# A change to a kernel

A Trainium2 kernel in raw Bass. Each change is traced through the code before it is run; then its result is given, and at the end why.

## The inputs

The reference program's inputs, by name, type and shape:

~~~text
L0_attn_x: float32 [2, 512, 512]
L0_attn_wq: float32 [512, 4096]
L0_attn_wk: float32 [512, 1024]
L0_attn_wv: float32 [512, 1024]
L0_attn_wo: float32 [4096, 512]
L0_ffn_gate_w: int32 [512, 1792]
L0_ffn_gate_z: int32 [4, 1792]
L0_ffn_gate_s: float32 [4, 1792]
L0_ffn_up_w: int32 [512, 1792]
L0_ffn_up_z: int32 [4, 1792]
L0_ffn_up_s: float32 [4, 1792]
L0_ffn_down_w: int32 [1792, 512]
L0_ffn_down_z: int32 [14, 512]
L0_ffn_down_s: float32 [14, 512]
~~~

## The kernel

This version passes the check below. Parts that the changes do not touch are left out, as marked.

~~~python
from contextlib import ExitStack
import numpy as np
import concourse.bass as bass
from concourse import mybir
F32 = mybir.dt.float32
F32R = mybir.dt.float32r
I32 = mybir.dt.int32
ALU = mybir.AluOpType
ACT = mybir.ActivationFunctionType
P = 128
BATCH, SEQ, HID = 2, 512, 512
TOK = BATCH * SEQ
KT = HID // P
TT = TOK // P
QB = SEQ // P
NKV, GQ = 8, 4
# ... lines 17 to 22 left out
def wait(eng, sem, count):
    if isinstance(count, int) and count <= 0:
        return
    eng.wait_ge(sem, count)
def three_passes(pe, out, stat, mov, first, last):
    pe.matmul(out, stat[1], mov[0], start=first, stop=False)
    pe.matmul(out, stat[0], mov[1], start=False, stop=False)
    return pe.matmul(out, stat[0], mov[0], start=False, stop=last)
class Shared:
    WORK = 11
    ROPE_AT = 5
    RING, DQ = 3, 2
    def __init__(self, nc, ctx):
        sb = lambda name, shape, dt=F32: ctx.enter_context(nc.sbuf_tensor(name, shape, dt))
        sem = lambda name: ctx.enter_context(nc.semaphore(name))
        self.ident = sb("ident_sb", [P, P])
        self.xt_hi = sb("xt_hi", [P, KT, TOK], F32R)
        self.xt_lo = sb("xt_lo", [P, KT, TOK], F32R)
        self.y = sb("y", [P, TT, HID])
# ... lines 42 to 58 stand in the diff
    def __init__(self, sh, weights):
        self.sh, self.weights = sh, weights
    @staticmethod
    def slot_of(kind, ii):
        return 4 + ii if kind == DOWN else 2 * ii + kind
    @staticmethod
    def index(n, at):
        return n * 6 + (4 + at)
    @staticmethod
    def ring_slot(at):
        return (4 + at) % Shared.RING
    def load(self, eng, n, at, kind, ii, pair):
        sh, s = self.sh, self.ring_slot(at)
        gate_w, gate_z, gate_s, up_w, up_z, up_s, down_w, down_z, down_s = self.weights
        to_w, to_z, to_s = sh.raw(s)
        wait(eng, sh.w_split, self.index(n, at) - sh.RING + 1)
        cols = bass.ds(pair * (2 * P) + ii * P, P)
        if kind == DOWN:
            row = bass.ds(pair * 2 + ii, 1)
            spread = lambda t: t[row, :].rearrange("a c -> (a c)").partition_broadcast(P)
            eng.dma_start(to_w, down_w[cols, :]).then_inc(sh.raw_in[s], 16)
            eng.dma_start(to_z, spread(down_z)).then_inc(sh.raw_in[s], 16)
            eng.dma_start(to_s, spread(down_s)).then_inc(sh.raw_in[s], 16)
        else:
            w, z, sc = (gate_w, gate_z, gate_s) if kind == GATE else (up_w, up_z, up_s)
            cut = lambda t: t.rearrange("p (k c) -> p k c", k=KT)
            eng.dma_start(cut(to_w), w[:, cols].rearrange("(k p) c -> p k c", p=P)).then_inc(sh.raw_in[s], 16)
            eng.dma_start(cut(to_z), z[:, cols].partition_broadcast(P)).then_inc(sh.raw_in[s], 16)
            eng.dma_start(cut(to_s), sc[:, cols].partition_broadcast(P)).then_inc(sh.raw_in[s], 16)
    def dequantise(self, dve, n, at):
        sh, s, q = self.sh, self.ring_slot(at), at % Shared.DQ
        k = self.index(n, at)
        w, z, sc = sh.raw(s)
        dve.wait_ge(sh.raw_in[s], (n * 2 + ((4 + at) // sh.RING + 1)) * 48)
        wait(dve, sh.w_split, k - sh.DQ + 1)
        dve.tensor_tensor(sh.dq(q), w, z, ALU.subtract).then_inc(sh.zero_off, 1)
        dve.wait_ge(sh.zero_off, k + 1)
        dve.tensor_tensor(sh.dq(q), sh.dq(q), sc, ALU.mult).then_inc(sh.scaled, 1)
    def target(self, kind, ii):
        flat = lambda w: w[:, self.slot_of(kind, ii), :, :].rearrange("p k c -> p (k c)")
        return flat(self.sh.w_hi), flat(self.sh.w_lo)
    def hi(self, act, n, at, kind, ii):
        act.wait_ge(self.sh.scaled, self.index(n, at) + 1)
        act.activation(self.target(kind, ii)[0], self.sh.dq(at % Shared.DQ), ACT.Copy).then_inc(self.sh.w_hi_done, 1)
    def lo(self, pool, n, at, kind, ii):
        hi, lo = self.target(kind, ii)
# ... lines 105 to 112 stand in the diff
        sil = sb("sil", [P, 2, 512])
        mid = sb("mid", [P, 2, 512])
        mid_hi = sb("mid_hi", [P, 2, TOK], F32R)
# ... lines 116 to 124 stand in the diff
        mid_split = sem("mid_split")
        down_ready = sem("down_ready")
        acc_done = sem("acc_done")
        res_in = sem("res_in")
        gate_done = sem("gate_done")
        gated = sem("gated")
        joined = sem("joined")
        stored = sem("stored")
        block = ctx.enter_context(nc.Block())
        def pieces(at0, at1):
            return [(at, *IN_BODY[at]) for at in range(at0, at1)]
# ... lines 136 to 141 left out
        def _(sp):
            def body(n, last):
                for at, kind, ii in pieces(0, 2 if last else 6):
                    fw.load(sp, n, at, kind, ii, n if at < 2 else n + 1)
            over_pairs(sp, body)
            sp.dma_start(res[:, :, :], x.rearrange("(t p) h -> p t h", p=P)).then_inc(res_in, 16)
            for t in range(TT):
                sp.wait_ge(joined, t + 1)
                sp.dma_start(out[t * P:(t + 1) * P, :], res[:, t, :]).then_inc(stored, 16)
            sp.wait_ge(stored, 16 * TT)
# ... lines 152 to 170 stand in the diff
                wait(pe, acc_done, n * TT + (t - 4 + 1))
                for ii in range(2):
                    last = three_passes(pe, ps_down[:, t % 4, :],
                                        (mid_hi[:, ii, t * P:(t + 1) * P], mid_lo[:, ii, t * P:(t + 1) * P]),
# ... lines 175 to 181 stand in the diff
            over_pairs(pe, body)
        @block.scalar
        def _(act):
            def silu(n, e):
# ... lines 186 to 192 stand in the diff
                wait(act, down_ready, n * TT)
                for at, kind, ii in pieces(0, 2):
                    fw.hi(act, n, at, kind, ii)
                for e in range(4):
                    silu(n, e)
                    if not last and e >= 2:
                        for at, kind, ii in pieces(2 * e - 2, 2 * e):
                            fw.hi(act, n, at, kind, ii)
            over_pairs(act, body)
            for t in range(TT):
                act.wait_ge(acc_done, TT * (PAIRS - 1) + t + 1)
                act.activation(acc[:, t, :], acc[:, t, :], ACT.Silu).then_inc(gate_done, 1)
        @block.gpsimd
        def _(pool):
            def split_mid(n, e):
                ii, hf = ORDER[e]
                pool.wait_ge(mid_hi_done, n * 4 + (e + 1))
                cols = slice(hf * 512, (hf + 1) * 512)
                pool.tensor_tensor(mid_lo[:, ii, cols], mid[:, e % 2, :], mid_hi[:, ii, cols].bitcast(F32),
                                   ALU.subtract).then_inc(mid_split, 1)
            def body(n, last):
                for at, kind, ii in pieces(0, 2):
                    fw.lo(pool, n, at, kind, ii)
                for e in range(4):
                    split_mid(n, e)
                    if not last and e >= 2:
                        for at, kind, ii in pieces(2 * e - 2, 2 * e):
                            fw.lo(pool, n, at, kind, ii)
            over_pairs(pool, body)
            for t in range(TT):
                pool.wait_ge(gate_done, t + 1)
                pool.tensor_tensor(acc[:, t, :], acc[:, t, :], sh.y[:, t, :], ALU.mult).then_inc(gated, 1)
        @block.vector
        def _(dve):
            def middle(n, e):
# ... lines 228 to 234 stand in the diff
                dve.wait_ge(gated, t + 1)
                dve.tensor_tensor(res[:, t, :], acc[:, t, :], res[:, t, :], ALU.add).then_inc(joined, 1)
            def body(n, last):
                for at in range(2):
                    fw.dequantise(dve, n, at)
                for e in range(4):
                    middle(n, e)
                    if not last and e >= 2:
                        for at in range(2 * e - 2, 2 * e):
                            fw.dequantise(dve, n, at)
                for t in range(TT):
                    dve.wait_ge(down_ready, n * TT + (t + 1))
                    if isinstance(n, int) and n == 0:
                        dve.tensor_copy(acc[:, t, :], ps_down[:, t % 4, :]).then_inc(acc_done, 1)
                    else:
                        dve.tensor_tensor(acc[:, t, :], ps_down[:, t % 4, :], acc[:, t, :], ALU.add).then_inc(acc_done, 1)
                    if last and t >= 2:
                        join(t - 2)
            over_pairs(dve, body)
# ... lines 254 to 260 stand in the diff
    ident, xt_hi, xt_lo, y, w_hi, w_lo = sh.ident, sh.xt_hi, sh.xt_lo, sh.y, sh.w_hi, sh.w_lo
    raw = [sh.work[:, s, :] for s in range(RING)]
# ... lines 263 to 268 stand in the diff
        cos = sb("cos", [P, SEQ])
        sin = sb("sin", [P, SEQ])
        mask = sb("mask_sb", [P, 2 * P])
        wo_hi = sb("wo_hi", [P, 2 * GQ * HID], F32R)
        wo_lo = sb("wo_lo", [P, 2 * GQ * HID], F32R)
        q_hi = sb("q_hi", [P, 2, GQ, SEQ], F32R)
        q_lo = sb("q_lo", [P, 2, GQ, SEQ], F32R)
        k_hi = sb("k_hi", [P, 2, P + SEQ], F32R)
        k_lo = sb("k_lo", [P, 2, P + SEQ], F32R)
        v_t = sb("v_t", [P, SEQ])
        v_hi = sb("v_hi", [P, 2, QB, P], F32R)
        v_lo = sb("v_lo", [P, 2, QB, P], F32R)
        probs = sb("probs", [P, GQ, 2 * P])
# ... lines 282 to 287 stand in the diff
        o_hi = sb("o_hi", [P, 2, GQ, P], F32R)
        o_lo = sb("o_lo", [P, 2, GQ, P], F32R)
# ... lines 290 to 296 stand in the diff
        ps_o = ps[:, 6, :]
        ps_y = ps[:, 7, :]
        x_in = [sem(f"x_in{t}") for t in range(TT)]
        ident_ld = sem("ident_ld")
        stat_done = sem("stat_done")
        var_done = sem("var_done")
        root_done = sem("root_done")
        newton = sem("newton")
        xn_done = sem("xn_done")
        turned = sem("turned")
# ... lines 307 to 312 stand in the diff
        w_hi_done = sem("w_hi_done")
        w_split = sem("w_split")
        proj_ready = sem("proj_ready")
        proj_drained = sem("proj_drained")
        v_hi_done = sem("v_hi_done")
        swapped = sem("swapped")
        sin_part = sem("sin_part")
# ... lines 320 to 323 left out
        shifted = sem("shifted")
# ... lines 325 to 336 left out
        block = ctx.enter_context(nc.Block())
        def over_heads(eng, body):
            body(0, False)
            with eng.Fori(1, NKV - 1) as g:
                body(g, False)
            body(NKV - 1, True)
        def load_weight(eng, g, p):
            s = p % RING
            wait(eng, w_split, g * NPIECE + (p - RING + 1))
            if p >= WO_:
# ... lines 347 to 353 stand in the diff
        def split_target(g, p):
            if p < WO_:
                flat = lambda w: w[:, p, :, :].rearrange("p k c -> p (k c)")
                return flat(w_hi), flat(w_lo)
            half = (g & 1) * (GQ * HID)
            at = bass.ds(half + (p - WO_) * HID, HID)
            return wo_hi[:, at], wo_lo[:, at]
        def weight_hi(act, g, p):
            act.wait_ge(raw_in[p % RING], g * 32 + (p // RING + 1) * 16)
            act.activation(split_target(g, p)[0], raw[p % RING][:, :], ACT.Copy).then_inc(w_hi_done, 1)
        def weight_lo(pool, g, p):
# ... lines 365 to 371 stand in the diff
        def _(sp):
            for t in range(0, TT, 2):
                sp.dma_start(xin[:, t, :], x[t * P:(t + 1) * P, :]).then_inc(x_in[t], 16)
            for p in range(2):
                load_weight(sp, 0, p)
            sp.dma_start(cos[:, :], cos_in).then_inc(table_in, 16)
            sp.dma_start(sin[:, :], sin_in).then_inc(table_in, 16)
            sp.dma_start(mask[:, :], mask_in).then_inc(table_in, 16)
            for p in range(2, NPIECE):
                load_weight(sp, 0, p)
            def body(g, last):
                if not last:
                    for p in range(NPIECE):
                        load_weight(sp, g + 1, p)
            over_heads(sp, body)
            sp.wait_ge(w_split, NKV * NPIECE)
            sp.wait_ge(rope_split, UNITS * 5)
            for at, (kind, ii) in enumerate(AHEAD):
                fw.load(sp, 0, at - 4, kind, ii, 0)
# ... lines 391 to 410 stand in the diff
                for h in range(GQ):
                    wait(pe, rope_split, unit * 5 + (h + 2))
                    q = [t[:, b, h, j * P:(j + 1) * P] for t in (q_hi, q_lo)]
                    k = [t[:, b, j * P:(j + 2) * P] for t in (k_hi, k_lo)]
                    last = three_passes(pe, ps_score[:, h, :], q, k, True, True)
                    if h % 2:
                        last.then_inc(scores_ready, 1)
            def turn_probs(n, j):
                wait(pe, pt_split, n)
                for h in range(GQ):
                    pe.wait_ge(probs_ready, n * GQ + (h + 1))
                    for w in range(0 if j else 1, 2):
                        last = pe.transpose(ps_pt[:, w, h * P:(h + 1) * P], probs[:, h, w * P:(w + 1) * P], ident[:, :])
# ... lines 424 to 430 stand in the diff
                    v = [t[:, b, j - 1 + w, :] for t in (v_hi, v_lo)]
                    last = three_passes(pe, ps_o[:, :], v, (pt_hi[:, w, :], pt_lo[:, w, :]), w == windows[0], w == 1)
                last.then_inc(o_ready, 1)
            def project_out(g, b, j):
                if (b, j) == (0, 0):
                    if isinstance(g, int) and g == 0:
                        return
                    owner = g + 1
                else:
                    owner = g
                    wait(pe, w_split, g * NPIECE + NPIECE)
                n = g * 8 + (4 * b + j)
                pe.wait_ge(o_split, n)
                wait(pe, y_added, n - 1)
                par = (j - 1) % 2
                for h in range(GQ):
                    last = three_passes(pe, ps_y[:, :], (o_hi[:, par, h, :], o_lo[:, par, h, :]),
                                        split_target(owner, WO_ + h), h == 0, h == GQ - 1)
                last.then_inc(y_ready, 1)
            def turn_x(group):
                for t in range(group * GROUP, (group + 1) * GROUP):
                    pe.wait_ge(xn_done, t + 1)
# ... lines 453 to 463 stand in the diff
            scores(0, 0, 0, 0)
            pe.wait_ge(xt_done, TT)
            def body(g, last):
                for b in range(2):
                    unit = g * 2 + b
                    ahead = not (last and b == 1)
                    gn, un, bn = (g, g * 2 + 1, 1) if b == 0 else (g + 1, g * 2 + 2, 0)
                    def ahead_project(*ks):
                        if ahead:
                            for k in ks:
                                project(gn, un, bn, k)
                    for j in range(QB):
                        n = g * 8 + (4 * b + j)
                        if j == 0:
                            ahead_project(0)
# ... lines 479 to 501 stand in the diff
                return (k_hi[:, b, P:P + SEQ], k_lo[:, b, P:P + SEQ]) if i == 0 else (q_hi[:, b, i - 1, :], q_lo[:, b, i - 1, :])
            def hi_of_roped(unit, b, i):
# ... lines 504 to 511 stand in the diff
                for h in range(GQ):
                    act.wait_ge(shifted, n * GQ + (h + 1))
                    act.activation(probs[:, h, cols], probs[:, h, cols], ACT.Exp, scale=-1.0, bias=neg_max[:, h:h + 1],
                                   accum_out=total[:, h:h + 1]).then_inc(exp_done, 1)
            def hi_of_probs(n, j):
                act.wait_ge(pt_ready, n + 1)
                w = slice(0 if j else 1, 2)
                act.activation(pt_hi[:, w, :], ps_pt[:, w, :], ACT.Copy).then_inc(pt_hi_done, 1)
            def hi_of_o(n, j):
                act.wait_ge(o_ready, n + 1)
                act.activation(o_hi[:, j % 2, :, :], ps_o.rearrange("p (h c) -> p h c", h=GQ), ACT.Copy).then_inc(o_hi_done, 1)
            def root_of_var(group):
                cols = slice(group * GROUP, (group + 1) * GROUP)
                act.wait_ge(var_done, TT // 2 * (group + 1) + group + 1)
                act.activation(root[:, cols], var[:, cols], ACT.Sqrt).then_inc(root_done, 1)
            def hi_of_x(group):
                for t in range(group * GROUP, (group + 1) * GROUP):
                    act.wait_ge(turned, t + 1)
                    act.activation(xt_hi[:, :, t * P:(t + 1) * P],
                                   ps[:, t, :].rearrange("p (k c) -> p k c", k=KT), ACT.Copy).then_inc(xt_hi_done, 1)
            for t in range(1, TT, 2):
                act.dma_start(xin[:, t, :], x[t * P:(t + 1) * P, :]).then_inc(x_in[t], 16)
            act.dma_start(ident[:, :], ident_in).then_inc(ident_ld, 16)
            root_of_var(0)
            for p in range(2):
                weight_hi(act, 0, p)
            hi_of_x(0)
# ... lines 539 to 599 stand in the diff
                par = (5 * b + i) % 2
                pool.wait_ge(swapped, unit * 5 + (i + 1))
# ... lines 602 to 609 stand in the diff
                hi, lo = (k_hi[:, b, P:P + SEQ], k_lo[:, b, P:P + SEQ]) if i == 0 else (q_hi[:, b, i - 1, :], q_lo[:, b, i - 1, :])
                pool.tensor_tensor(lo, roped[:, (5 * b + i) % 2, :], hi.bitcast(F32), ALU.subtract).then_inc(rope_split, 1)
            for p in range(2):
                weight_lo(pool, 0, p)
            pool.wait_ge(table_in, 48)
            for p in range(2, 6):
                weight_lo(pool, 0, p)
# ... lines 617 to 624 stand in the diff
                for b in range(2):
# ... lines 626 to 647 stand in the diff
            for t in (k_hi, k_lo):
                dve.memset(t[:, :, 0:P].bitcast(F32), 0.0).then_inc(pad_done, 1)
            def statistics(tiles):
                for t in tiles:
                    dve.wait_ge(x_in[t], 16)
                    dve.bn_stats(stats[:, t, :], xin[:, t, :]).then_inc(stat_done, 1)
                    dve.wait_ge(stat_done, t + 1)
                    dve.bn_aggr(mv[:, t, :], stats[:, t, :]).then_inc(var_done, 1)
            def variance(group):
                c = slice(group * GROUP, (group + 1) * GROUP)
                dve.wait_ge(var_done, GROUP * (group + 1) + group)
                dve.tensor_scalar(var[:, c], mv[:, c, 1], EPS, None, ALU.add).then_inc(var_done, 1)
            def normed(group):
                c = slice(group * GROUP, (group + 1) * GROUP)
                done = 5 * group
                dve.wait_ge(root_done, group + 1)
                dve.reciprocal(r0[:, c], root[:, c]).then_inc(newton, 1)
                dve.wait_ge(newton, done + 1)
                dve.tensor_tensor(r2[:, c], r0[:, c], r0[:, c], ALU.mult).then_inc(newton, 1)
                dve.wait_ge(newton, done + 2)
                dve.tensor_tensor(corr[:, c], r2[:, c], var[:, c], ALU.mult).then_inc(newton, 1)
                dve.wait_ge(newton, done + 3)
                dve.tensor_scalar(r2[:, c], corr[:, c], -0.5, 1.5, ALU.mult, ALU.add).then_inc(newton, 1)
                dve.wait_ge(newton, done + 4)
                dve.tensor_tensor(rstd[:, c], r0[:, c], r2[:, c], ALU.mult).then_inc(newton, 1)
                dve.wait_ge(newton, done + 5)
                for t in range(group * GROUP, (group + 1) * GROUP):
                    dve.tensor_scalar(xin[:, t, :], xin[:, t, :], mv[:, t, 0:1], rstd[:, t:t + 1],
                                      ALU.subtract, ALU.mult).then_inc(xn_done, 1)
            def lo_of_x(group):
                for t in range(group * GROUP, (group + 1) * GROUP):
                    dve.wait_ge(xt_hi_done, t + 1)
# ... lines 680 to 696 stand in the diff
                for h in range(GQ):
                    if h % 2 == 0:
                        dve.wait_ge(scores_ready, n * 2 + (h // 2 + 1))
                        dve.memset(waited[:, h // 2:h // 2 + 1], 0.0).then_inc(bank_seen, 1)
                    dve.tensor_tensor_reduce(probs[:, h, cols], ps_score[:, h, cols], mask[:, cols], -SM_SCALE, 3.0e38,
                                             ALU.add, ALU.min, neg_max[:, h:h + 1]).then_inc(shifted, 1)
            def normalise(n, j):
                cols = slice(0 if j else P, 2 * P)
                dve.wait_ge(exp_done, n * GQ + GQ)
                dve.reciprocal(inv[:, :], total[:, :]).then_inc(inv_done, 1)
                dve.wait_ge(inv_done, n + 1)
                for h in range(GQ):
                    dve.tensor_scalar(probs[:, h, cols], probs[:, h, cols], inv[:, h:h + 1], None,
                                      ALU.mult).then_inc(probs_ready, 1)
            def lo_of_probs(n, j):
                dve.wait_ge(pt_hi_done, n + 1)
                w = slice(0 if j else 1, 2)
                dve.tensor_tensor(pt_lo[:, w, :], ps_pt[:, w, :], pt_hi[:, w, :].bitcast(F32), ALU.subtract).then_inc(pt_split, 1)
            def lo_of_o(n, j):
                dve.wait_ge(o_hi_done, n + 1)
                dve.tensor_tensor(o_lo[:, j % 2, :, :], ps_o.rearrange("p (h c) -> p h c", h=GQ),
                                  o_hi[:, j % 2, :, :].bitcast(F32), ALU.subtract).then_inc(o_split, 1)
            def add_y(g, b, j):
                if isinstance(g, int) and (g, b, j) == (0, 0, 0):
                    return
                tile = (4 * b + j - 1) % TT
                if isinstance(g, int) and (g, b, j) == (0, 0, 1):
                    dve.wait_ge(y_zeroed, 1)
                dve.wait_ge(y_ready, g * 8 + (4 * b + j))
                if isinstance(g, int) and g == 0 and tile < TT - 1:
                    dve.tensor_copy(y[:, tile, :], ps_y).then_inc(y_added, 1)
                else:
                    dve.tensor_tensor(y[:, tile, :], ps_y, y[:, tile, :], ALU.add).then_inc(y_added, 1)
            statistics(range(0, GROUP))
            variance(0)
# ... lines 732 to 749 stand in the diff
                for b in range(2):
                    ahead = not (last and b == 1)
                    un, bn = (g * 2 + 1, 1) if b == 0 else (g * 2 + 2, 0)
                    for j in range(QB):
# ... lines 754 to 784 stand in the diff
    with ExitStack() as ctx:
        sh = Shared(nc, ctx)
        x = a["L0_attn_x"].rearrange("b s h -> (b s) h")
        fw = FfnWeights(sh, [a[f"L0_ffn_{m}_{v}"] for m in ("gate", "up", "down") for v in "wzs"])
        attention_block(nc, sh, fw, x, a["L0_attn_wq"], a["L0_attn_wk"], a["L0_attn_wv"], a["L0_attn_wo"],
                        a["rope_cos"], a["rope_sin"], a["mask"], a["ident"])
        ffn_block(nc, sh, fw, x, out.rearrange("b s h -> (b s) h"))
def shape_constants():
# ... lines 793 to 795 left out
    cos, sin = np.cos(angle), np.sin(angle)
    q, c = np.arange(P)[:, None], np.arange(2 * P)[None, :]
    mask = np.where((c > q) & (c <= q + P), np.float32(0.0), np.float32(MASKED))
    return {
        "ident": np.eye(P, dtype=np.float32),
        "rope_cos": np.concatenate([cos, cos]),
# ... lines 802 to 804 left out
def kernel(**inputs):
# ... lines 806 to 810 left out
    aps = {name: nc.dram_tensor(name, a.shape, mybir.dt.from_np(a.dtype), kind="ExternalInput").ap()
           for name, a in arrays.items()}
    out = nc.dram_tensor("out", (BATCH, SEQ, HID), F32, kind="ExternalOutput").ap()
# ... lines 814 to 816 left out
~~~

## The check

Each version is built for the chip and then run in the instruction-level simulator with its race detector on. The run must end, and the outputs must be finite and agree with the reference within bounds. A version can fail by a data race, a semaphore race, a deadlock, NaN or inf, wrong values, a read of memory that it has not written, or a refusal by the build. The simulator fills memory that was never written with NaN and refuses most reads of bytes that still belong to an earlier tile. The race detector takes semaphore waits and drains, with what follows from them, as order. Queue order serves between TensorE's matmuls and transposes, except in the row-tile case below; on another engine it does not order a compute instruction's write after an earlier compute instruction's read, whatever the distance. It also counts as data races, when nothing orders them, two engines on one PSUM bank and 32-partition quadrant, reads included; two matmuls from different row tiles of one tiling mode into one bank and quadrant; and two Pool instructions in which different Q7 cores both read or both write the same 16 partitions, the cores being counted from each operand's start partition. A wait on an engine's compute instruction covers its earlier compute instructions. Most reads of SBUF or PSUM bytes last written under another tensor's name are refused, padding included.

## Change 1, to the kernel above

~~~diff
--- before.py
+++ after.py
@@ -42,17 +42,27 @@
         self.work = sb("work", [P, self.WORK, 512])
         self.w_hi = sb("w_hi", [P, 6, KT, P], F32R)
         self.w_lo = sb("w_lo", [P, 6, KT, P], F32R)
+        self.ps = ctx.enter_context(nc.psum_tensor("ps", [P, 8, 512], F32))
         self.raw_in = [sem(f"ffn_raw_in{s}") for s in range(self.RING)]
         self.zero_off = sem("zero_off")
         self.scaled = sem("scaled")
         self.w_hi_done = sem("ffn_w_hi_done")
         self.w_split = sem("ffn_w_split")
+        self.gu_ready = sem("gu_ready")
     def raw(self, s):
         w, z, sc = (self.work[:, 3 * s + i, :] for i in range(3))
         return w.bitcast(I32), z.bitcast(I32), sc
     def dq(self, q):
         return self.work[:, 3 * self.RING + q, :]
+    def gate_up(self, pe, e, kind):
+        ii, hf = ORDER[e]
+        s, cols = FfnWeights.slot_of(kind, ii), slice(hf * 512, (hf + 1) * 512)
+        for k in range(KT):
+            last = three_passes(pe, self.ps[:, 2 * (e % 2) + kind, :], (self.w_hi[:, s, k, :], self.w_lo[:, s, k, :]),
+                                (self.xt_hi[:, k, cols], self.xt_lo[:, k, cols]), k == 0, k == KT - 1)
+        last.then_inc(self.gu_ready, 1)
 GATE, UP, DOWN = 0, 1, 2
+ORDER = [(0, 0), (1, 0), (0, 1), (1, 1)]
 AHEAD = [(GATE, 0), (UP, 0), (GATE, 1), (UP, 1)]
 IN_BODY = [(DOWN, 0), (DOWN, 1)] + AHEAD
 class FfnWeights:
@@ -105,8 +115,7 @@
         pool.wait_ge(self.sh.w_hi_done, self.index(n, at) + 1)
         pool.tensor_tensor(lo, self.sh.dq(at % Shared.DQ), hi.bitcast(F32), ALU.subtract).then_inc(self.sh.w_split, 1)
 def ffn_block(nc, sh, fw, x, out):
-    ORDER = [(0, 0), (1, 0), (0, 1), (1, 1)]
-    xt_hi, xt_lo, w_hi, w_lo = sh.xt_hi, sh.xt_lo, sh.w_hi, sh.w_lo
+    gu_ready = sh.gu_ready
     with ExitStack() as ctx:
         sb = lambda name, shape, dt=F32: ctx.enter_context(nc.sbuf_tensor(name, shape, dt))
         sem = lambda name: ctx.enter_context(nc.semaphore(name))
@@ -116,9 +125,8 @@
         mid_lo = sb("mid_lo", [P, 2, TOK], F32R)
         acc = sb("ffn_acc", [P, TT, HID])
         res = sb("res", [P, TT, HID])
-        ps = ctx.enter_context(nc.psum_tensor("ffn_ps", [P, 8, 512], F32))
-        ps_gate, ps_up, ps_down = ps[:, 0:2, :], ps[:, 2:4, :], ps[:, 4:8, :]
-        gu_ready = sem("gu_ready")
+        ps = sh.ps
+        ps_down = ps[:, 4:8, :]
         silu_done = sem("silu_done")
         mid_done = sem("mid_done")
         mid_hi_done = sem("mid_hi_done")
@@ -152,19 +160,14 @@
         @block.tensor
         def _(pe):
             def gate_up(n, e):
-                ii, hf = ORDER[e]
-                for kind, bank in ((GATE, ps_gate), (UP, ps_up)):
+                ii = ORDER[e][0]
+                for kind in (GATE, UP):
                     wait(pe, sh.w_split, fw.index(n, 2 * ii + kind - 4) + 1)
                     if kind == GATE:
                         wait(pe, silu_done, n * 4 + (e - 1))
                     else:
                         wait(pe, mid_done, n * 4 + (e - 1))
-                    s = fw.slot_of(kind, ii)
-                    for k in range(KT):
-                        last = three_passes(pe, bank[:, e % 2, :], (w_hi[:, s, k, :], w_lo[:, s, k, :]),
-                                            (xt_hi[:, k, hf * 512:(hf + 1) * 512], xt_lo[:, k, hf * 512:(hf + 1) * 512]),
-                                            k == 0, k == KT - 1)
-                    last.then_inc(gu_ready, 1)
+                    sh.gate_up(pe, e, kind)
             def down(n, t):
                 pe.wait_ge(mid_split, n * 4 + (2 if t < TT // 2 else 4))
                 wait(pe, sh.w_split, fw.index(n, 0) + 2)
@@ -175,7 +178,7 @@
                                         fw.target(DOWN, ii), ii == 0, ii == 1)
                 last.then_inc(down_ready, 1)
             def body(n, last):
-                for e in range(4):
+                for e in range(2 if isinstance(n, int) and n == 0 else 0, 4):
                     gate_up(n, e)
                 for t in range(TT):
                     down(n, t)
@@ -186,7 +189,7 @@
                 ii, hf = ORDER[e]
                 act.wait_ge(gu_ready, n * 8 + (2 * e + 1))
                 wait(act, mid_done, n * 4 + (e - 1))
-                act.activation(sil[:, e % 2, :], ps_gate[:, e % 2, :], ACT.Silu).then_inc(silu_done, 1)
+                act.activation(sil[:, e % 2, :], ps[:, 2 * (e % 2) + GATE, :], ACT.Silu).then_inc(silu_done, 1)
                 act.wait_ge(mid_done, n * 4 + (e + 1))
                 act.activation(mid_hi[:, ii, hf * 512:(hf + 1) * 512], mid[:, e % 2, :], ACT.Copy).then_inc(mid_hi_done, 1)
             def body(n, last):
@@ -228,7 +231,7 @@
                 dve.wait_ge(gu_ready, n * 8 + (2 * e + 2))
                 dve.wait_ge(silu_done, n * 4 + (e + 1))
                 wait(dve, mid_split, n * 4 + (e - 1))
-                dve.tensor_tensor(mid[:, e % 2, :], sil[:, e % 2, :], ps_up[:, e % 2, :], ALU.mult).then_inc(mid_done, 1)
+                dve.tensor_tensor(mid[:, e % 2, :], sil[:, e % 2, :], ps[:, 2 * (e % 2) + UP, :], ALU.mult).then_inc(mid_done, 1)
             def join(t):
                 if t == 0:
                     dve.wait_ge(res_in, 16)
@@ -254,7 +257,7 @@
             for t in range(TT - 2, TT):
                 join(t)
 def attention_block(nc, sh, fw, x, wq, wk, wv, wo, cos_in, sin_in, mask_in, ident_in):
-    V_, K_, Q_, WO_ = 0, 1, 2, 6
+    K_, Q_, V_, WO_ = 0, 1, 5, 6
     NPIECE = 10
     RING = 5
     UNITS = NKV * BATCH
@@ -263,6 +266,7 @@
     swap, direct, roped = (sh.work[:, Shared.ROPE_AT + 2 * i:Shared.ROPE_AT + 2 * i + 2, :] for i in range(3))
     xin = y
     PROJ = 7
+    TURN = 6
     with ExitStack() as ctx:
         sb = lambda name, shape, dt=F32: ctx.enter_context(nc.sbuf_tensor(name, shape, dt))
         sem = lambda name: ctx.enter_context(nc.semaphore(name))
@@ -282,6 +286,7 @@
         neg_max = sb("neg_max", [P, GQ])
         total = sb("total", [P, GQ])
         waited = sb("waited", [P, 2])
+        preload = sb("preload", [P, 2])
         inv = sb("inv", [P, GQ])
         pt_hi = sb("pt_hi", [P, 2, GQ * P], F32R)
         pt_lo = sb("pt_lo", [P, 2, GQ * P], F32R)
@@ -290,7 +295,7 @@
         stats = sb("stats", [P, TT, 6])
         mv = sb("mv", [P, TT, 2])
         var, root, r0, r2, corr, rstd = (sb(name, [P, TT]) for name in ("var", "root", "r0", "r2", "corr", "rstd"))
-        ps = ctx.enter_context(nc.psum_tensor("att_ps", [P, 8, 512], F32))
+        ps = sh.ps
         ps_proj = ps[:, 0:2, :]
         ps_score = ps[:, 2:4, :].rearrange("p a (h c) -> p (a h) c", h=2)
         ps_pt = ps[:, 4:6, :]
@@ -307,6 +312,7 @@
         xt_hi_done = sem("xt_hi_done")
         xt_done = sem("xt_done")
         y_zeroed = sem("y_zeroed")
+        preloaded = sem("preloaded")
         table_in = sem("table_in")
         pad_done = sem("pad_done")
         raw_in = [sem(f"att_raw_in{s}") for s in range(RING)]
@@ -347,7 +353,7 @@
                 src = wo[bass.ds(g * (GQ * P) + (p - WO_) * P, P), :]
                 dst = raw[s][:, :]
             else:
-                w, col = ((wv, g * P), (wk, g * P))[p] if p < Q_ else (wq, g * (GQ * P) + (p - Q_) * P)
+                w, col = (wk, g * P) if p == K_ else (wv, g * P) if p == V_ else (wq, g * (GQ * P) + (p - Q_) * P)
                 src = w[:, bass.ds(col, P)].rearrange("(k p) c -> p k c", p=P)
                 dst = raw[s][:, :].rearrange("p (k c) -> p k c", k=KT)
             eng.dma_start(dst, src).then_inc(raw_in[s], 16)
@@ -365,7 +371,9 @@
             pool.wait_ge(w_hi_done, g * NPIECE + (p + 1))
             hi, lo = split_target(g, p)
             pool.tensor_tensor(lo, raw[p % RING][:, :], hi.bitcast(F32), ALU.subtract).then_inc(w_split, 1)
-        SPLIT_AT = {(0, 1): (0, 1), (0, 2): (2, 3), (0, 3): (4,), (1, 0): (5, 6), (1, 1): (7,), (1, 2): (8,), (1, 3): (9,)}
+        SPLIT_AT = {(0, 1): (0, 1), (0, 2): (2, 3), (0, 3): (4, 5), (1, 0): (6,), (1, 1): (7,), (1, 2): (8,), (1, 3): (9,)}
+        FFN_AT = ((0,), (1,), (2, 3), ())
+        bank = lambda b, k: ps_proj[:, (PROJ * b + k) % 2, :]
         GROUP = TT // 2
         POSITION = {0: 0, 1: 1, 2: 3, 3: 4, 4: 5, 5: 6}
         @block.sync
@@ -391,20 +399,19 @@
         @block.tensor
         def _(pe):
             def project(g, unit, b, k):
-                if k == 2:
+                if k == TURN:
                     return turn_v(unit, b)
-                p = k if k < 2 else k - 1
-                wait(pe, w_split, g * NPIECE + (p + 1))
+                wait(pe, w_split, g * NPIECE + (k + 1))
                 wait(pe, proj_drained, unit * PROJ + (k - 1))
                 for t in range(KT):
                     cols = slice(b * SEQ, (b + 1) * SEQ)
-                    last = three_passes(pe, ps_proj[:, (PROJ * b + k) % 2, :], (w_hi[:, p, t, :], w_lo[:, p, t, :]),
+                    last = three_passes(pe, bank(b, k), (w_hi[:, k, t, :], w_lo[:, k, t, :]),
                                         (xt_hi[:, t, cols], xt_lo[:, t, cols]), t == 0, t == KT - 1)
                 last.then_inc(proj_ready, 1)
             def turn_v(unit, b):
-                wait(pe, proj_drained, unit * PROJ + 1)
+                pe.wait_ge(proj_drained, unit * PROJ + TURN)
                 for t in range(QB):
-                    last = pe.transpose(ps_proj[:, (PROJ * b + 2) % 2, t * P:(t + 1) * P], v_t[:, t * P:(t + 1) * P], ident[:, :])
+                    last = pe.transpose(bank(b, TURN)[:, t * P:(t + 1) * P], v_t[:, t * P:(t + 1) * P], ident[:, :])
                 last.then_inc(proj_ready, 1)
             def scores(n, unit, b, j):
                 wait(pe, shifted, n * GQ)
@@ -424,7 +431,7 @@
                 last.then_inc(pt_ready, 1)
             def weigh_values(n, unit, b, j):
                 pe.wait_ge(pt_split, n + 1)
-                pe.wait_ge(proj_drained, unit * PROJ + 3)
+                pe.wait_ge(proj_drained, unit * PROJ + PROJ)
                 wait(pe, o_split, n)
                 windows = range(0 if j else 1, 2)
                 for w in windows:
@@ -453,11 +460,16 @@
                     for k in range(KT):
                         last = pe.transpose(ps[:, t, k * P:(k + 1) * P], xin[:, t, k * P:(k + 1) * P], ident[:, :])
                     last.then_inc(turned, 1)
+            def ffn_product(e, kind):
+                if e == 1:
+                    pe.wait_ge(shifted, UNITS * QB * GQ)
+                pe.wait_ge(sh.w_split, 2 * e + kind + 1)
+                sh.gate_up(pe, e, kind)
             pe.wait_ge(ident_ld, 16)
             turn_x(0)
             pe.wait_ge(xt_done, GROUP)
             for k in range(PROJ):
-                if k == 5:
+                if k == 3:
                     turn_x(1)
                 project(0, 0, 0, k)
             pe.wait_ge(pad_done, 2)
@@ -479,23 +491,28 @@
                         turn_probs(n, j)
                         if j < QB - 1:
                             scores(g * 8 + (4 * b + j + 1), unit, b, j + 1)
-                        ahead_project(*((1,), (2, 3), (5, 6), ())[j])
+                        ahead_project(*((1,), (2,), (4, 5), (6,))[j])
+                        if not ahead and j == 2:
+                            ffn_product(0, GATE)
+                        if not ahead and j == 3:
+                            ffn_product(1, GATE)
                         project_out(g, b, j)
                         if j == QB - 1 and ahead:
                             scores(g * 8 + (4 * b + j + 1), un, bn, 0)
                         weigh_values(n, unit, b, j)
                         if j == 1:
-                            ahead_project(4)
+                            ahead_project(3)
+                        if not ahead and j >= 2:
+                            ffn_product(j - 2, UP)
             over_heads(pe, body)
             project_out(NKV - 1, 1, QB)
         @block.scalar
         def _(act):
             def swap_halves(unit, b, i):
-                k = 1 if i == 0 else i + 2
                 par = (5 * b + i) % 2
-                act.wait_ge(proj_ready, unit * PROJ + (k + 1))
+                act.wait_ge(proj_ready, unit * PROJ + (i + 1))
                 wait(act, rope_sum, unit * 5 + (i - 1))
-                src = ps_proj[:, (PROJ * b + k) % 2, :]
+                src = bank(b, i)
                 act.activation(swap[0:P // 2, par, :], src[P // 2:P, :], ACT.Copy)
                 act.activation(swap[P // 2:P, par, :], src[0:P // 2, :], ACT.Copy).then_inc(swapped, 1)
             def rope_target(b, i):
@@ -504,8 +521,8 @@
                 act.wait_ge(rope_sum, unit * 5 + (i + 1))
                 act.activation(rope_target(b, i)[0], roped[:, (5 * b + i) % 2, :], ACT.Copy).then_inc(rope_hi, 1)
             def hi_of_v(unit, b):
-                act.wait_ge(proj_ready, unit * PROJ + 3)
-                act.activation(v_hi[:, b, :, :], ps_proj[:, (PROJ * b + 2) % 2, :].rearrange("p (t c) -> p t c", t=QB),
+                act.wait_ge(proj_ready, unit * PROJ + PROJ)
+                act.activation(v_hi[:, b, :, :], bank(b, TURN).rearrange("p (t c) -> p t c", t=QB),
                                ACT.Copy).then_inc(v_hi_done, 1)
             def exps(n, j):
                 cols = slice(0 if j else P, 2 * P)
@@ -539,61 +556,65 @@
             for p in range(2, 6):
                 weight_hi(act, 0, p)
             swap_halves(0, 0, 0)
-            hi_of_v(0, 0)
             hi_of_roped(0, 0, 0)
             swap_halves(0, 0, 1)
             root_of_var(1)
+            act.wait_ge(root_done, 2)
+            act.activation(preload[:, 0:1], root[:, 0:1], ACT.Exp).then_inc(preloaded, 1)
             hi_of_roped(0, 0, 1)
             swap_halves(0, 0, 2)
             hi_of_roped(0, 0, 2)
             hi_of_x(1)
             for i in range(3, 5):
                 swap_halves(0, 0, i)
+                for p in range(2 * i, 2 * i + 2):
+                    weight_hi(act, 0, p)
                 hi_of_roped(0, 0, i)
+            hi_of_v(0, 0)
             exps(0, 0)
-            for p in range(6, NPIECE):
-                weight_hi(act, 0, p)
             def body(g, last):
                 for b in range(2):
                     ahead = not (last and b == 1)
                     un, bn = (g * 2 + 1, 1) if b == 0 else (g * 2 + 2, 0)
                     for j in range(QB):
                         n = g * 8 + (4 * b + j)
+                        if ahead and j == 0:
+                            swap_halves(un, bn, 0)
                         hi_of_probs(n, j)
                         if ahead and j == 2:
-                            hi_of_roped(un, bn, 2)
+                            hi_of_roped(un, bn, 3)
+                        if ahead and j == 3:
+                            hi_of_v(un, bn)
                         if j < QB - 1:
                             exps(g * 8 + (4 * b + j + 1), j + 1)
                         elif ahead:
                             exps(g * 8 + (4 * b + j + 1), 0)
                         if ahead and j == 0:
-                            swap_halves(un, bn, 0)
-                        if ahead and j == 1:
-                            hi_of_v(un, bn)
+                            hi_of_roped(un, bn, 0)
                             swap_halves(un, bn, 1)
-                            hi_of_roped(un, bn, 1)
-                        if ahead and j == 2:
-                            swap_halves(un, bn, 3)
-                            swap_halves(un, bn, 4)
-                            hi_of_roped(un, bn, 3)
-                        hi_of_o(n, j)
-                        if ahead and j == 0:
-                            hi_of_roped(un, bn, 0)
                         if ahead and j == 1:
                             swap_halves(un, bn, 2)
                         if ahead and j == 2:
+                            swap_halves(un, bn, 4)
                             hi_of_roped(un, bn, 4)
+                        if not ahead:
+                            act.wait_ge(proj_ready, UNITS * PROJ)
+                            for at in FFN_AT[j]:
+                                fw.hi(act, 0, at - 4, *AHEAD[at])
+                        hi_of_o(n, j)
+                        if ahead and j < 2:
+                            hi_of_roped(un, bn, j + 1)
+                        if ahead and j == 1:
+                            swap_halves(un, bn, 3)
                         if not last:
                             for p in SPLIT_AT.get((b, j), ()):
                                 if p < WO_:
-                                    act.wait_ge(proj_ready, (g * 2 + 1) * PROJ + (POSITION[p] + 1))
+                                    act.wait_ge(proj_ready, (g * 2 + 1) * PROJ + (p + 1))
                                 else:
                                     wait(act, y_ready, g * 8)
                                 weight_hi(act, g + 1, p)
-                        elif b == 1:
-                            act.wait_ge(proj_ready, UNITS * PROJ)
-                            fw.hi(act, 0, j - 4, *AHEAD[j])
             over_heads(act, body)
+            act.activation(preload[:, 1:2], root[:, 0:1], ACT.Silu)
         @block.gpsimd
         def _(pool):
             def rotate(unit, b, i):
@@ -602,8 +623,7 @@
                 wait(pool, rope_split, unit * 5 + (i - 1))
                 pool.tensor_tensor(roped[:, par, :], swap[:, par, :], sin[:, :], ALU.mult).then_inc(sin_part, 1)
                 pool.wait_ge(sin_part, unit * 5 + (i + 1))
-                k = 1 if i == 0 else i + 2
-                pool.wait_ge(proj_drained, unit * PROJ + (k + 1))
+                pool.wait_ge(proj_drained, unit * PROJ + (i + 1))
                 pool.tensor_tensor(roped[:, par, :], roped[:, par, :], direct[:, par, :], ALU.add).then_inc(rope_sum, 1)
             def lo_of_roped(unit, b, i):
                 pool.wait_ge(rope_hi, unit * 5 + (i + 1))
@@ -617,8 +637,6 @@
             for i in range(5):
                 rotate(0, 0, i)
                 lo_of_roped(0, 0, i)
-            for p in range(6, NPIECE):
-                weight_lo(pool, 0, p)
             pool.wait_ge(turned, TT)
             pool.memset(y[:, TT - 1, :], 0.0).then_inc(y_zeroed, 1)
             def body(g, last):
@@ -626,22 +644,24 @@
                     ahead = not (last and b == 1)
                     un, bn = (g * 2 + 1, 1) if b == 0 else (g * 2 + 2, 0)
                     for j in range(QB):
+                        if ahead and j == 0:
+                            rotate(un, bn, 0)
+                            lo_of_roped(un, bn, 0)
                         if ahead and j < 2:
-                            rotate(un, bn, j)
-                            lo_of_roped(un, bn, j)
+                            rotate(un, bn, j + 1)
+                            lo_of_roped(un, bn, j + 1)
                         if ahead and j == 1:
-                            rotate(un, bn, 2)
+                            rotate(un, bn, 3)
                         if ahead and j == 2:
-                            lo_of_roped(un, bn, 2)
-                            rotate(un, bn, 3)
+                            lo_of_roped(un, bn, 3)
                             rotate(un, bn, 4)
-                            lo_of_roped(un, bn, 3)
                             lo_of_roped(un, bn, 4)
                         if not last:
                             for p in SPLIT_AT.get((b, j), ()):
                                 weight_lo(pool, g + 1, p)
-                        elif b == 1:
-                            fw.lo(pool, 0, j - 4, *AHEAD[j])
+                        if not ahead:
+                            for at in FFN_AT[j]:
+                                fw.lo(pool, 0, at - 4, *AHEAD[at])
             over_heads(pool, body)
         @block.vector
         def _(dve):
@@ -680,17 +700,16 @@
                     dve.tensor_tensor(xt_lo[:, :, t * P:(t + 1) * P], ps[:, t, :].rearrange("p (k c) -> p k c", k=KT),
                                       xt_hi[:, :, t * P:(t + 1) * P].bitcast(F32), ALU.subtract).then_inc(xt_done, 1)
             def drain_v(unit, b):
-                dve.wait_ge(proj_ready, unit * PROJ + 1)
-                dve.tensor_copy(v_t[:, :], ps_proj[:, (PROJ * b) % 2, :]).then_inc(proj_drained, 1)
+                dve.wait_ge(proj_ready, unit * PROJ + (V_ + 1))
+                dve.tensor_copy(v_t[:, :], bank(b, V_)).then_inc(proj_drained, 1)
             def lo_of_v(unit, b):
                 dve.wait_ge(v_hi_done, unit + 1)
-                dve.tensor_tensor(v_lo[:, b, :, :], ps_proj[:, (PROJ * b + 2) % 2, :].rearrange("p (t c) -> p t c", t=QB),
+                dve.tensor_tensor(v_lo[:, b, :, :], bank(b, TURN).rearrange("p (t c) -> p t c", t=QB),
                                   v_hi[:, b, :, :].bitcast(F32), ALU.subtract).then_inc(proj_drained, 1)
             def cos_part(unit, b, i):
-                k = 1 if i == 0 else i + 2
                 dve.wait_ge(swapped, unit * 5 + (i + 1))
                 wait(dve, rope_sum, unit * 5 + (i - 1))
-                dve.tensor_tensor(direct[:, (5 * b + i) % 2, :], ps_proj[:, (PROJ * b + k) % 2, :], cos[:, :],
+                dve.tensor_tensor(direct[:, (5 * b + i) % 2, :], bank(b, i), cos[:, :],
                                   ALU.mult).then_inc(proj_drained, 1)
             def mask_and_max(n, j):
                 cols = slice(0 if j else P, 2 * P)
@@ -732,18 +751,23 @@
             normed(0)
             lo_of_x(0)
             dve.wait_ge(table_in, 48)
-            drain_v(0, 0)
             statistics(range(GROUP, GROUP + 2))
             cos_part(0, 0, 0)
-            lo_of_v(0, 0)
             statistics(range(GROUP + 2, TT))
             variance(1)
             cos_part(0, 0, 1)
             normed(1)
             cos_part(0, 0, 2)
             lo_of_x(1)
-            for i in range(3, 5):
-                cos_part(0, 0, i)
+            cos_part(0, 0, 3)
+            dve.wait_ge(w_split, WO_)
+            for p in (6, 7):
+                weight_lo(dve, 0, p)
+            cos_part(0, 0, 4)
+            for p in (8, 9):
+                weight_lo(dve, 0, p)
+            drain_v(0, 0)
+            lo_of_v(0, 0)
             mask_and_max(0, 0)
             normalise(0, 0)
             def body(g, last):
@@ -754,31 +778,32 @@
                         n = g * 8 + (4 * b + j)
                         nxt = g * 8 + (4 * b + j + 1)
                         if ahead and j == 0:
-                            drain_v(un, bn)
+                            cos_part(un, bn, 0)
                         lo_of_probs(n, j)
+                        if ahead and j == 3:
+                            lo_of_v(un, bn)
                         if j == QB - 1:
                             add_y(g, b, j)
                         if j < QB - 1:
                             mask_and_max(nxt, j + 1)
                         elif ahead:
                             mask_and_max(nxt, 0)
-                        if ahead and j == 1:
-                            lo_of_v(un, bn)
                         if ahead and j < QB - 1:
-                            cos_part(un, bn, (0, 1, 3)[j])
+                            cos_part(un, bn, (1, 2, 4)[j])
+                        if not ahead:
+                            for at in FFN_AT[j]:
+                                fw.dequantise(dve, 0, at - 4)
                         if j < QB - 1:
                             normalise(nxt, j + 1)
                         elif ahead:
                             normalise(nxt, 0)
                         if ahead and j == 2:
-                            cos_part(un, bn, 4)
+                            drain_v(un, bn)
                         if j < QB - 1:
                             add_y(g, b, j)
                         lo_of_o(n, j)
                         if ahead and j == 1:
-                            cos_part(un, bn, 2)
-                        if last and b == 1:
-                            fw.dequantise(dve, 0, j - 4)
+                            cos_part(un, bn, 3)
             over_heads(dve, body)
             add_y(NKV - 1, 1, QB)
 def build(nc, a, out):
~~~

### Trace

1. Hunks in order.
- `Shared` gains one PSUM tensor `ps`, `gu_ready` and `gate_up`, which writes bank `2*(e%2)+kind`.
- `ffn_block` uses `sh.ps`. Pair 0 skips e=0,1 on PE. `silu` and `middle` read the new banks.
- Pieces become K=0, Q=1..4, V=5, with `TURN=6`. `preload` and `preloaded` are new.
- `load_weight`, `SPLIT_AT`, `FFN_AT` and `bank` follow the new order.
- PE: `proj_drained` counts change, `turn_x(1)` moves to k==3, and `ffn_product` writes banks 0..3 in the last unit.
- ACT, Pool and DVE are rescheduled. `weight_lo` of pieces 6..9 of g=0 moves from Pool to DVE. Two `preload` activations are added.

2. Does `proj_drained` still count in k order? The DVE prologue runs cos 0..4, `drain_v`, `lo_of_v`. The body runs j0: cos 0, 1; j1: cos 2, 3; j2: cos 4, `drain_v`; j3: `lo_of_v`. That gives 7 per unit, in order.
- `project` waits `unit*7+k-1`, so projection k-2 has been drained, and it held the same bank, parity (7b+k)%2.
- Unit 1, k=0 writes bank 1 and waits 6, which is `drain_v(0,0)` on bank(0,5)=1. k=1 writes bank 0 and waits 7, which is `lo_of_v`.
- `turn_v` waits `unit*7+6`, covering `v_t` and cos 4 on its own bank.
- ACT's PSUM reads precede DVE's through `swapped` and `v_hi_done`.
- `drain_v` waits `proj_ready` `unit*7+6`, which lies behind the previous `turn_v`, the reader of `v_t`.

3. Can two engines race on `w_split`? Pool gives increments 1..6. `dve.wait_ge(w_split, WO_)` puts DVE's 7..10 after them. Pool's 11th waits `w_hi_done` 11. That comes from `weight_hi(1,0)` at (0,1), issued after ACT's waits on `shifted`, which DVE raises after piece 9. So every value has one increment that meets it. DVE already writes F32R in `lo_of_x`, and both inputs here start at partition 0 in SBUF. The removed Pool loop held only the `w_hi_done` waits, which travel with `weight_lo`.

4. Does the prologue stall?
- Loads 6..9 need `w_split` 2..5, all from Pool.
- ACT runs swap 3, hi 6, 7, roped 3, swap 4, hi 8, 9, roped 4. DVE runs cos 3, lo 6, 7, cos 4, lo 8, 9.
- Roped 3 needs `rope_sum` 4, hence cos 3, which precedes lo 6. Roped 4 needs cos 4, which precedes lo 8.
- `turn_x(1)` needs `normed(1)`. That follows cos 1 and `root_of_var(1)`, which depend on projections 0 and 1 only.
- `lo_of_x(1)` needs `hi_of_x(1)`, which follows roped 2, and cos 2 is issued before `lo_of_x(1)`.
Each wait is met by work issued earlier.

5. A middle trip, g=3, b=0, un=7.
- j0: PE projects 0, turns probs, scores, projects 1. Cos 1 needs swap 1, which follows `exps` (mask issued already) and roped 0 (cos 0 issued already).
- j1: project 2 waits cos 0, project 3 waits cos 1. Cos 3 follows `lo_of_o`, and swap 3 follows `hi_of_o`.
- j2: projections 4 and 5 wait cos 2 and cos 3. Roped 4 needs cos 4, which DVE issues before `normalise`.
- j3: `turn_v` waits `drain_v` of j2, and `scores` waits `rope_split` from j2.
- Overwriting `w_hi` slot p waits `proj_ready` 49+p+1. Slots 0, 1 are split at j1, 2, 3 at j2 and 4, 5 at j3, each after its projection is issued. `w_lo` follows through `w_hi_done`.
- Load (4,5) needs `w_split` 41, given at j1, and load (4,6) needs 42.
- `swap`, `direct` and `roped` keep the `rope_sum` and `rope_split` waits at i-1, which clear the same parity.
No cycle appears, and no slot is overwritten early.

6. Last unit, g=7, b=1: are banks 0..3 free for `ffn_product`?
- Banks 0 and 1 were last read by `drain_v` and by `hi_of_v`/`lo_of_v`. PE passed `pe.wait_ge(proj_drained, unit*PROJ+PROJ)` = 112 in `weigh_values` at j0, before the j2 writes.
- Banks 2 and 3 are `ps_score`, read by `mask_and_max`. The wait is `shifted` 16*4*4 = 256, and 64 blocks times 4 heads give 256, so it is the last increment.
- Earlier score matmuls are ordered by the TensorE queue. The Trainium skill, PSUM — Partial Sum Buffer, states that matmuls start and complete in program order.
- Each group opens with `k == 0` as start and owns a whole bank.

7. Are the FFN weights ready, without a stall?
- e=0 has ii=0 and uses slots 0, 1 at `sh.w_split` 1, 2. e=1 has ii=1 and uses slots 2, 3 at 3, 4. This matches `AHEAD`.
- `fw.hi` follows `act.wait_ge(proj_ready, 112)`, so the attention projections have finished with those slots.
- `dequantise` at=2 waits split 1 for dq 0, and at=3 waits split 2 for dq 1. Load 3 waits split 1. These come from j0 and j1.
- Hi 2 and 3 follow `exps` of the last block, whose mask DVE issues before the dequantise. `normalise` then follows, and PE's j3 work runs.
- The work slots are released by SP's waits `w_split` 80 and `rope_split` 80.

8. FFN counts. `gu_ready` enters at 4. `silu(0,0)` waits 1 and reads bank 0, and `middle(0,1)` waits 4 and reads bank 3. PE at e=2 waits `silu_done` 1 before bank 0 and `mid_done` 1 before bank 1. At n=1, e=0 it waits 3 and 3, the readers of e=2. Pair 0 ends at 8, matching `n*8`. The bytes are read under the name `ps` that wrote them. `over_pairs` is left out; the DVE body already tests n==0 as an int. What a block boundary orders is also not in the printed lines, and it matters for `ps_down` over banks 4..7.

9. `preload`. The Exp waits `root_done` 2 and reads `root[:, 0:1]`, written by group 0. The final Silu writes column 1, a different word, and carries no semaphore. `preload` is never read. If tensors are placed in allocation order, it lies about 95,000 bytes into the attention scope, past the 57,344 bytes of printed FFN tensors. Later ACT increments cover it.

10. SBUF in bytes per partition.
- Shared: 512 + 49,152 + 22,528 + 24,576 = 96,768.
- Attention: 4,096 + 1,024 + 32,768 + 32,768 + 10,240 + 2,048 + 8,192 + 4,096 + 8,192 + 8,192 = 111,616.
- Small tensors: 504, plus 8 new.
- The total is 208,896 before padding, against about 212,992 by the Trainium skill, SBUF — State Buffer. It fits. PSUM holds one tensor of 8 banks.

11. Forecast. The printed lines showed no race, cycle or wrong index. The riskiest new access is `ffn_product(1, GATE)` writing bank 2 over the scores, closed by `pe.wait_ge(shifted, UNITS * QB * GQ)`. Next is the two-engine `w_split`, closed by `dve.wait_ge(w_split, WO_)`. The remaining doubt lies in the block boundary and the unsignalled Silu. The version is expected to pass.

Verdict before the run: it passes the check (chance of passing: 82 in 100).

### Result

The version passed the check.

## Why change 1 passed

A near version read memory that it had not written, or went out of bounds:

~~~text
RuntimeError: Attempt to read data for psum tensor ffn_ps (id: 2) accessed memory that's potentially conflicting with
  - att_ps (line 297, 
~~~

From that version to this one:

~~~diff
--- before.py
+++ after.py
@@ -43,4 +43,5 @@
         self.w_hi = sb("w_hi", [P, 6, KT, P], F32R)
         self.w_lo = sb("w_lo", [P, 6, KT, P], F32R)
+        self.ps = ctx.enter_context(nc.psum_tensor("ps", [P, 8, 512], F32))
         self.raw_in = [sem(f"ffn_raw_in{s}") for s in range(self.RING)]
         self.zero_off = sem("zero_off")
@@ -54,9 +55,9 @@
     def dq(self, q):
         return self.work[:, 3 * self.RING + q, :]
-    def gate_up(self, pe, ps, e, kind):
+    def gate_up(self, pe, e, kind):
         ii, hf = ORDER[e]
         s, cols = FfnWeights.slot_of(kind, ii), slice(hf * 512, (hf + 1) * 512)
         for k in range(KT):
-            last = three_passes(pe, ps[:, 2 * (e % 2) + kind, :], (self.w_hi[:, s, k, :], self.w_lo[:, s, k, :]),
+            last = three_passes(pe, self.ps[:, 2 * (e % 2) + kind, :], (self.w_hi[:, s, k, :], self.w_lo[:, s, k, :]),
                                 (self.xt_hi[:, k, cols], self.xt_lo[:, k, cols]), k == 0, k == KT - 1)
         last.then_inc(self.gu_ready, 1)
@@ -125,5 +126,5 @@
         acc = sb("ffn_acc", [P, TT, HID])
         res = sb("res", [P, TT, HID])
-        ps = ctx.enter_context(nc.psum_tensor("ffn_ps", [P, 8, 512], F32))
+        ps = sh.ps
         ps_down = ps[:, 4:8, :]
         silu_done = sem("silu_done")
@@ -167,5 +168,5 @@
                     else:
                         wait(pe, mid_done, n * 4 + (e - 1))
-                    sh.gate_up(pe, ps, e, kind)
+                    sh.gate_up(pe, e, kind)
             def down(n, t):
                 pe.wait_ge(mid_split, n * 4 + (2 if t < TT // 2 else 4))
@@ -295,5 +296,5 @@
         mv = sb("mv", [P, TT, 2])
         var, root, r0, r2, corr, rstd = (sb(name, [P, TT]) for name in ("var", "root", "r0", "r2", "corr", "rstd"))
-        ps = ctx.enter_context(nc.psum_tensor("att_ps", [P, 8, 512], F32))
+        ps = sh.ps
         ps_proj = ps[:, 0:2, :]
         ps_score = ps[:, 2:4, :].rearrange("p a (h c) -> p (a h) c", h=2)
@@ -464,5 +465,5 @@
                     pe.wait_ge(shifted, UNITS * QB * GQ)
                 pe.wait_ge(sh.w_split, 2 * e + kind + 1)
-                sh.gate_up(pe, ps, e, kind)
+                sh.gate_up(pe, e, kind)
             pe.wait_ge(ident_ld, 16)
             turn_x(0)
~~~

The change moves the gate and up products of pair 0, e=0 and e=1, into the attention block. `ffn_product` writes banks 0 to 3 there. `silu` and `middle` read those banks later in `ffn_block`, where PE skips them through `range(2 if isinstance(n, int) and n == 0 else 0, 4)`. Four banks therefore carry live data across the block boundary.

The deciding rule comes from the check's statement: most reads of bytes last written under another tensor's name are refused. The message agrees with it.

The passing version meets the rule through one tensor, `nc.psum_tensor("ps", [P, 8, 512], F32)` in `Shared`. Both blocks take it with `ps = sh.ps`, and `gate_up` writes `self.ps`.

The near version kept `att_ps` and `ffn_ps`, and `ffn_product` called `sh.gate_up(pe, ps, e, kind)` with the attention tensor. The message names a read of `ffn_ps` in conflict with `att_ps`. It does not name the instruction; likely it is `silu(0, 0)` on bank 0.

The original kernel also had both names. There `gate_up` wrote banks 0 to 3 and `down` banks 4 to 7, under `ffn_ps`, before `ffn_block` read them.

The Trainium skill, PSUM — Partial Sum Buffer, gives PSUM 8 banks per partition, so two 8-bank tensors cover the same bytes. On a chip the near version would likely read the right values (not run).

The trace in hindsight. Step 8 decided it: "The bytes are read under the name `ps` that wrote them" is the point on which the near version failed. Step 11 named other accesses as the riskiest and left this one out of its ranking.

Step 8 rested on left-out `over_pairs` and on the unprinted block boundary. Step 9 rested on a guess of allocation order. Step 10 took its limit from the skill page, and left-out tensors may be missing from the sum. The pass settles, for the checker only, the order before `ps_down` on banks 4 to 7, the final Silu without a semaphore, and the SBUF fit.

To carry over. When a change moves a producer into an earlier block while its reader stays in a later one, check that both use one tensor allocated outside the two scopes. The checker refuses most reads under one name of PSUM banks last written under another; two names alone, as in the original kernel, do no harm.
